# A change to a kernel

A Trainium2 kernel in raw Bass. Each change is traced through the code before it is run; then its result is given, and at the end why.

## The inputs

From the reference program:

~~~python
kernel_name = 'mk_decoder_preln_d1_seqx_r8_d09ab9'
~~~

The reference program's inputs, by name, type and shape:

~~~text
x: float32 [32, 64, 256]
ctx_512: float32 [32, 64, 64]
L0_attn_ln_q_g: float32 [256]
L0_attn_ln_q_b: float32 [256]
L0_attn_Wq: float32 [256, 256]
L0_attn_bq: float32 [256]
L0_attn_ln_kv_g: float32 [256]
L0_attn_ln_kv_b: float32 [256]
L0_attn_Wkv: float32 [256, 512]
L0_attn_bkv: float32 [512]
L0_attn_ln_h_g: float32 [16]
L0_attn_ln_h_b: float32 [16]
L0_attn_Wo: float32 [256, 256]
L0_attn_bo: float32 [256]
L0_xattn_Wq: float32 [2048, 256]
L0_xattn_w_kc_q: float32 [16, 128, 192]
L0_xattn_w_kc_kv: float32 [16, 128, 64]
L0_xattn_W_qr: float32 [16, 192, 64]
L0_xattn_W_kr: float32 [16, 64, 64]
L0_xattn_Wo: float32 [256, 2048]
L0_ffn_Wr: float32 [256, 8]
L0_ffn_Wg: float32 [8, 256, 256]
L0_ffn_Wu: float32 [8, 256, 256]
L0_ffn_Wd: float32 [8, 256, 256]
~~~

## The kernel

This version passes the check below. Parts that the changes do not touch are left out, as marked.

~~~python
from contextlib import ExitStack, contextmanager
from itertools import islice
import numpy as np
import concourse.bass as bass
from concourse import mybir
F32 = mybir.dt.float32
F32R = mybir.dt.float32r
I32 = mybir.dt.int32
ALU = mybir.AluOpType
ACT = mybir.ActivationFunctionType
AX = mybir.AxisListType.X
EPS = 1e-5
B, S, D = 32, 64, 256
P = 128
NT = B * S // P
KD = D // P
H, HD = 16, 16
NP = H // 2
VW = 2 * HD + 2
XH, XK, XC, XQ = 16, 128, 64, 192
HQ = XQ // 2
E, F = 8, 256
KF = F // P
def constants():
# ... lines 25 to 54 left out
    c["before"] = np.tile((i[None, :] < i[:, None]).astype(np.float64).reshape(1, -1), (P, 1))
# ... lines 56 to 70 left out
class Program:
# ... lines 72 to 77 left out
        self.last = {}
# ... lines 79 to 100 left out
    def do(self, engine, fn, after=(), name=None):
# ... lines 102 to 104 left out
    def dma(self, channel, fn, after=(), name=None, engine="sync"):
# ... lines 106 to 110 left out
    def named(self, name, done):
        if name:
            self.last[name] = done
            if self.trips[-1] > 1:
                self.inside.add(name)
        return done
    def add(self, engine, fn, after, counter):
        after = [self.ref(a) if isinstance(a, str) else a for a in after] + self.gate.pop(engine, [])
# ... lines 119 to 128 left out
    def value(self, d, k):
        if isinstance(d, Carried):
# ... lines 131 to 135 left out
            assert self.base(c, k) >= 1, "a wait for a register's value needs to be positive"
# ... lines 137 to 144 left out
    def emit(self):
        with self.nc.Block() as block:
            for engine, segments in self.queues.items():
                def body(e, segments=segments):
                    known = {}
                    for k, steps in enumerate(segments):
                        if not steps:
                            continue
                        waits = [[v for a in after for v in self.value(a, k)] for _, after, _ in steps]
                        if self.trips[k] == 1:
                            self.run(e, steps, waits, None, known)
# ... lines 156 to 161 left out
                        with e.Fori(0, self.trips[k]) as i:
                            self.run(e, steps, waits, i, dict(known))
                {"tensor": block.tensor, "vector": block.vector, "scalar": block.scalar,
                 "gpsimd": block.gpsimd, "sync": block.sync}[engine](body)
    def run(self, e, steps, waits, i, known):
        moving = {}
        for (fn, _, counter), w in zip(steps, waits):
# ... lines 169 to 187 left out
def decoder(nc, a, const_dram, const_at, out, phases=3):
    ctx = ExitStack()
    with ctx:
        pr = Program(nc, ctx)
        T = lambda fn, after=(), name=None: pr.do("tensor", fn, after, name)
        V = lambda fn, after=(), name=None: pr.do("vector", fn, after, name)
        A = lambda fn, after=(), name=None: pr.do("scalar", fn, after, name)
        G = lambda fn, after=(), name=None: pr.do("gpsimd", fn, after, name)
        ctx.enter_context(nc.allow_non_contiguous_dma(reason="small parameter vectors"))
        bank = [ctx.enter_context(nc.psum_tensor(f"bank{i}", [P, 512], F32)) for i in range(8)]
# ... lines 198 to 200 left out
        C = lambda name: cst[:, const_at[name][0]:const_at[name][1]]
# ... lines 202 to 217 left out
        ex = [keep(f"ex{i}", [P, 512]) for i in range(2)]
# ... lines 219 to 221 left out
        ident = C("ident")
        s1 = Space(nc, keep.at)
        yr = [Space(nc, s1.at)("yr0", [P, 2, 512])]
# ... lines 225 to 245 left out
        wo1 = s1("wo1", [P, KD, D])
        borow = s1("borow", [P, D])
        qT = [s1(f"qT{i}", [P, 2, 256]) for i in range(2)]
        kbd = [s1(f"kbd{i}", [P, 2, 4, P]) for i in range(2)]
# ... lines 250 to 252 left out
        aT = s1("aT", [P, KD, 256])
# ... lines 254 to 268 left out
        woT = Space(nc, third)("woT", [P, XH, D])
# ... lines 270 to 303 left out
        def mm(e, o, l, r, start, stop):
            return e.matmul(o, l, r, start=start, stop=stop, skip_group_check=True)
# ... lines 306 to 330 left out
        dwo = pr.dma("wo1", lambda e, i: e.dma_start(wo1[:, :, :], a["L0_attn_Wo"].rearrange("(k p) n -> p k n", p=P)))
# ... lines 332 to 342 left out
        A(lambda e, i: e.activation(sel[:, :, :], C("sel").rearrange("p (x c) -> p x c", x=4)[0:16], ACT.Copy), [dcst], "sel")
        A(lambda e, i: e.activation(selp[:, :, :], C("sel").rearrange("p (x c) -> p x c", x=4)[0:16], ACT.Copy, scale=-1.0), [dcst], "selp")
        zero = [G(lambda e, i, t=t: e.memset(t[:, :, :], 0.0)) for t in (vbd[0], vbd[1])]
        for t in (vbd[0], vbd[1]):
            G(lambda e, i, t=t: e.tensor_copy(
                t[:, :, :].rearrange("p b (n w) -> p (b n) w", w=VW)[:, :, 2 * HD:VW],
                C("half").rearrange("p (o w) -> p o w", o=1).broadcast_to([P, 4 * NP, 2])), [dcst, zero[-1]], "vones")
        def projection_weights():
# ... lines 351 to 363 left out
            def bias_rows(e, i):
                for k in range(KD):
                    mm(e, bank[4][:, 0:D], bwide[:, 0, k, :], w1[:, k, 0:D], k == 0, k == KD - 1)
                for k in range(KD):
                    last = mm(e, bank[5][:, :], bwide[:, 1, k, :], w1[:, k, D:3 * D], k == 0, k == KD - 1)
                return last
            t = T(bias_rows, ["bwide", dw[0], dw[-1]])
            V(lambda e, i: e.tensor_tensor(crow[:, 0:D], bank[4][:, 0:D], brow[:, 0:D], ALU.add), [t, dbr[-1]])
            t = V(lambda e, i: e.tensor_tensor(crow[:, D:3 * D], bank[5][:, :], brow[:, D:3 * D], ALU.add), name="crow")
# ... lines 373 to 375 left out
        def output_bias():
            def value_bias_T(e, i):
                for k in range(KD):
                    last = e.transpose(bank[6][:, k * P:(k + 1) * P], crow[:, 2 * D + k * P:2 * D + (k + 1) * P], ident)
                return last
            t = T(value_bias_T, ["crow", dcst])
            t = A(lambda e, i: e.activation(cvT[:, :, :], bank[6][:, 0:2 * P].rearrange("p (k c) -> p k c", k=KD), ACT.Copy), [t])
            def out_bias(e, i):
                for k in range(KD):
                    last = mm(e, bank[7][:, 0:D], cvT[:, k, :], wo1[:, k, :], k == 0, k == KD - 1)
                return last
            t = T(out_bias, [t, dwo])
            V(lambda e, i: e.tensor_tensor(borow[:, :], bank[7][:, 0:D], brow[:, 3 * D:4 * D], ALU.add), [t], "borow")
        def layer_norm(tag, xs, n, self_attn, after):
            for t in range(n):
                V(lambda e, i, t=t: e.bn_stats(stat[:, t, :], xs(t)(i)), list(after) + ["mv"], "stat")
# ... lines 392 to 395 left out
            if self_attn:
                V(lambda e, i: e.tensor_scalar(small[:, 0:2], var, 1.0 + EPS, EPS * EPS, ALU.mult, ALU.add), ["mv", "rstd"])
                u = V(lambda e, i: e.tensor_scalar(small[:, 2:4], var, EPS, None, ALU.add), ["mv"])
# ... lines 399 to 402 left out
            else:
                u = V(lambda e, i: e.tensor_scalar(small[:, 0:n], var, EPS, None, ALU.add), ["mv", "rstd"])
                G(lambda e, i: e.tensor_tensor(rstd[:, 0:n], small[:, 0:n], C("power")[:, 4:4 + n], ALU.pow), [u, "xhat"], "rstd")
            def scale():
                for t in range(n):
                    V(lambda e, i, t=t: e.tensor_scalar(xhat[:, t, :], xs(t)(i), mv[:, t, 0:1], rstd[:, t:t + 1],
                                                        ALU.subtract, ALU.mult), ["rstd", "xhatT"], "xhat")
            return scale
        def normed(blk, c):
            yield from idle(6)
            scale = layer_norm("self", lambda t: tiles(lambda i: 2 * blk(i) + t, 1), 2, True, [dx0, dx1[-1]] if blk(0) > 1 else [dx0])
            yield from idle(3)
            scale()
        def normed_T(c):
            at = slice(256 * c, 256 * c + 256)
            yield from idle(1)
            def xhat_T(e, i):
                for k in range(KD):
                    for t in range(2):
                        last = e.transpose(bank[0][:, k * 256 + t * P:k * 256 + (t + 1) * P], xhat[:, t, k * P:(k + 1) * P], ident)
                return last
            T(xhat_T, ["xhat", "bank0", dcst], "xhatT")
            src = bank[0][:, :].rearrange("p (k n) -> p k n", k=KD)
            A(lambda e, i: e.activation(xth[:, :, at], src, ACT.Copy), ["xhatT", f"proj{c}"], "xth")
            V(lambda e, i: e.tensor_tensor(xtl[:, :, at], src, xth[:, :, at].bitcast(F32), ALU.subtract), ["xth", f"proj{c}"], "bank0")
            pr.named(f"xt{c}", pr.last["bank0"])
            V(lambda e, i: e.tensor_copy(hrow[c][:, 0:2], top[:, 2:4]), ["hrow_read"])
            V(lambda e, i: e.tensor_scalar(hrow[c][:, 2:4], rstd[:, 2:4], 4.0, None, ALU.mult), ["rstd", "hrow_read"], f"hrow{c}")
            pr.named("hstd", pr.last[f"hrow{c}"])
        cols = lambda c, t: slice(256 * c + t * P, 256 * c + (t + 1) * P)
        def project_rotate(c):
            yield from idle(5)
            for t in range(2):
                def qk(e, i, t=t):
                    o = bank[1 + t]
                    for k in range(KD):
                        last = mm3(e, o[:, :], xth[:, k, cols(c, t)], xtl[:, k, cols(c, t)],
                                   w1h[:, k, 0:512], w1l[:, k, 0:512], k == 0, False)
                    return last
                def bias(e, i, t=t):
                    mm(e, bank[1 + t][:, :], onesr[0:1, :], crh[0:1, :], False, False)
                    return mm(e, bank[1 + t][:, :], onesr[0:1, :], crl[0:1, :], False, True)
                T(qk, [f"xt{c}", f"bank{1 + t}", "w1l"])
                T(bias, ["crow_split"], "qk")
                A(lambda e, i, t=t: e.activation(qkb[:, t, :], bank[1 + t][:, :], ACT.Copy), ["qk", "rot_g", "rot_v"], f"bank{1 + t}")
                pr.named("qkb", pr.last[f"bank{1 + t}"])
                yield from idle(2 - t)
            pair = qkb[:, :, :].rearrange("p t (h f two) -> p (t h) f two", f=8, two=2)
            ev, od = pair[:, :, :, 0], pair[:, :, :, 1]
            yp = yr[c][:, :, :].rearrange("p t (h f two) -> p (t h) f two", f=8, two=2)
            cc = C("rotc").rearrange("p (o f) -> p o f", o=1).broadcast_to([P, 64, 8])
            ss = C("rots").rearrange("p (o f) -> p o f", o=1).broadcast_to([P, 64, 8])
            pv = [q[:, :].rearrange("p (h f) -> p h f", f=8) for q in prod]
            G(lambda e, i: e.tensor_tensor(pv[2], ev, ss, ALU.mult), ["qkb", "rot_g"], "p2")
            V(lambda e, i: e.tensor_tensor(pv[3], od, cc, ALU.mult), ["qkb", "rot_g"], "p3")
            G(lambda e, i: e.tensor_tensor(yp[:, :, :, 1], pv[2], pv[3], ALU.add), ["p2", "p3", f"ynT{c}"], "rot_g")
# ... lines 459 to 461 left out
            V(lambda e, i: e.tensor_tensor(yp[:, :, :, 0], pv[0], pv[1], ALU.subtract), ["p0", "p1", f"ynT{c}"], "rot_v")
        def head_norm(c):
# ... lines 464 to 469 left out
            y3 = yr[c][:, :, :].rearrange("p t (h d) -> p (t h) d", d=HD)
            wide = lambda v: v[:, :].rearrange("p (h o) -> p h o", o=1).broadcast_to([P, 64, HD])
            V(lambda e, i: e.tensor_reduce(hsum[:, :], y3, AX, ALU.add), ["rot_v", "rot_g"], "hsum")
            yield
            V(lambda e, i: e.scalar_tensor_tensor(y3, wide(hsum), -1.0 / HD, y3, ALU.mult, ALU.add), ["hsum"], "centred")
            yield
            A(lambda e, i: e.activation(sq[:, :, :], yr[c][:, :, :], ACT.Square), ["centred", "hss"], "sq")
            T(vv, [f"xt{c}", "bank1"], f"proj{c}")
            yield
            for b in range(4):
                r, t = slice(64 * (b % 2), 64 * (b % 2) + 64), b // 2
                for h2 in range(2):
                    u = A(lambda e, i, b=b, r=r, t=t, h2=h2: e.activation(
                        vbd[c][64 * h2:64 * h2 + 64, b, :].rearrange("p (n w) -> p n w", w=VW)[:, :, HD * h2:HD * h2 + HD],
                        bank[1][r, t * D:(t + 1) * D].rearrange("p (n h d) -> p n h d", n=NP, h=2)[:, :, h2, :], ACT.Copy),
                        [f"proj{c}", f"av{c}", "vones"], "bank1")
            pr.named(f"values{c}", u)
            V(lambda e, i: e.tensor_reduce(hvar[:, :], sq[:, :, :].rearrange("p t (h d) -> p (t h) d", d=HD), AX, ALU.add), ["sq", "yn"], "hss")
            for t in range(2):
                V(lambda e, i, t=t: e.tensor_scalar(hvar[:, 32 * t:32 * t + 32], hvar[:, 32 * t:32 * t + 32], hrow[c][:, t:t + 1], EPS,
                                                    ALU.mult, ALU.add), ["hss", f"hrow{c}"], "hvar")
            yield
            V(lambda e, i: e.tensor_scalar(newton[:, :].bitcast(I32), hvar[:, :].bitcast(I32), 1, None, ALU.logical_shift_right), ["hvar"], "guess")
            V(lambda e, i: e.tensor_scalar(half_v[:, :], hvar[:, :], -0.5, None, ALU.mult), ["hvar"], "half_v")
            V(lambda e, i: e.tensor_scalar(hstd[:, :].bitcast(I32), newton[:, :].bitcast(I32), -1.0, float(0x5f3759df), ALU.mult, ALU.add),
              ["guess"], "root")
            for n in range(3):
                V(lambda e, i: e.tensor_tensor(newton[:, :], hstd[:, :], hstd[:, :], ALU.mult), ["root"], "n1")
                V(lambda e, i: e.tensor_tensor(newton[:, :], newton[:, :], half_v[:, :], ALU.mult), ["n1", "half_v"], "n2")
                V(lambda e, i: e.scalar_tensor_tensor(hstd[:, :], newton[:, :], 1.5, hstd[:, :], ALU.add, ALU.mult), ["n2"], "root")
                if n == 1:
                    yield
            for t in range(2):
                V(lambda e, i, t=t: e.tensor_scalar(hstd[:, 32 * t:32 * t + 32], hstd[:, 32 * t:32 * t + 32], hrow[c][:, 2 + t:3 + t], None,
                                                    ALU.mult), ["root"], "hscale")
            pr.named("hrow_read", pr.last["hscale"])
            V(lambda e, i: e.tensor_tensor(y3, y3, wide(hstd), ALU.mult), ["hscale", "sq"], "yn")
            yield
            for t in range(2):
                def yn_T(e, i, t=t):
                    for n in range(4):
                        last = e.transpose(bank[0][:, n * P:(n + 1) * P], yr[c][:, t, n * P:(n + 1) * P], ident)
                    return last
                T(yn_T, ["yn", "bank0"], f"ynT{c}")
                A(lambda e, i, t=t: e.activation(
                    qT[c][:, :, t * P:(t + 1) * P], bank[0][:, 0:256].rearrange("p (t n) -> p t n", t=2), ACT.Identity,
                    bias=hcol[:, 1:2], scale=hcol[:, 0:1]), [f"ynT{c}", f"scores{c}", dh[-1]])
                for h2 in range(2):
                    u = A(lambda e, i, t=t, h2=h2: e.activation(
                        kbd[c][:, :, 2 * t:2 * t + 2, 64 * h2:64 * h2 + 64],
                        bank[0][:, 256:512].rearrange("p (t b l) -> p t b l", t=2, b=2), ACT.Identity,
                        bias=kcol[:, h2, 1:2], scale=kcol[:, h2, 0:1]), [f"ynT{c}", f"scores{c}", "kcol"], f"keys{c}")
                pr.named("bank0", u)
                yield
        def softmax_steps(j, s, scale, tb, mrow, free=()):
            p2 = j % 2
            def step_copy():
                A(lambda e, i: e.activation(ssb[p2][:, :], bank[s][:, :], ACT.Copy), [f"S{s}", f"ssbT{p2}"], f"ssb{p2}")
            def step_T():
                def go(e, i):
                    for n in range(4):
                        last = e.transpose(bank[tb][:, n * P:(n + 1) * P], ssb[p2][:, n * P:(n + 1) * P], ident)
                    return last
                T(go, [f"ssb{p2}", "maxs"], f"ssbT{p2}")
                V(lambda e, i: e.tensor_reduce(maxs[:, :], bank[tb][:, :].rearrange("p (n l) -> p n l", l=64), AX, ALU.max),
                  [f"ssbT{p2}", "mlow"], "maxs")
                V(lambda e, i: e.tensor_copy(mhl[:, 0:8], maxs[:, :]), ["maxs", "maxTT"], "mhigh")
                V(lambda e, i: e.tensor_tensor(mhl[:, 8:16], maxs[:, :], mhl[:, 0:8].bitcast(F32), ALU.subtract), ["mhigh"], "mlow")
            def step_maxT():
                T(lambda e, i: e.transpose(mrow, mhl[:, :].bitcast(F32), ident), ["mlow", "maxT"] + list(free), "maxTT")
                V(lambda e, i: e.tensor_copy(maxT[:, :], mrow), ["maxTT", "shift"], "maxT")
            def step_shift():
                def go(e, i):
                    for n in range(4):
                        last = mm(e, bank[s][:, n * P:(n + 1) * P], sel[:, n, :], maxT[:, :], False, n == 3)
                    return last
                T(go, ["maxT", f"ssb{p2}", "sel"], "shift")
                A(lambda e, i: e.activation(ex[p2][:, :], bank[s][:, :], ACT.Exp, scale=scale), ["shift", f"pv{p2}"], f"ex{p2}")
            return step_copy, step_T, step_maxT, step_shift
        def weighted_values(j, c):
            def go(e, i):
                for tt in range(2):
                    for b in range(4):
                        n = tt * 4 + j
                        last = mm(e, bank[6 + b // 2][64 * (b % 2):64 * (b % 2) + 64, n * VW:(n + 1) * VW],
                                  ex[j % 2][:, (tt * 4 + b) * 64:(tt * 4 + b + 1) * 64],
                                  vbd[c][:, b, n * VW:(n + 1) * VW], True, True)
                return last
            T(go, [f"ex{j % 2}", f"values{c}", "an"], f"pv{j % 2}")
            pr.named(f"av{c}", pr.last[f"pv{j % 2}"])
        def attention(c):
            def scores(j):
                def go(e, i):
                    for tt in range(2):
                        for b in range(4):
                            r = slice(32 * j, 32 * j + 32)
                            last = mm(e, bank[3 + j % 2][:, (tt * 4 + b) * 64:(tt * 4 + b + 1) * 64],
                                      kbd[c][r, tt, b, :], qT[c][r, tt, b * 64:(b + 1) * 64],
                                      tt == 0 and b == 0, tt == 1 and b == 3)
                    return last
                T(go, [f"keys{c}", f"ex{j % 2}"], f"S{3 + j % 2}")
                pr.named(f"scores{c}", pr.last[f"S{3 + j % 2}"])
            steps = [softmax_steps(j, 3 + j % 2, 0.25, 5, bank[6][0:16, NP * VW:NP * VW + P]) for j in range(4)]
            yield
            scores(0)
            steps[0][0]()
            yield
            for j in range(4):
                steps[j][1]()
                if j:
                    weighted_values(j - 1, c)
                if j < 3:
                    scores(j + 1)
                    steps[j + 1][0]()
                steps[j][2]()
                yield
                steps[j][3]()
                yield
        def attention_out(blk, c):
            yield from idle(1)
            weighted_values(3, c)
            yield
            for t in range(2):
                o4 = bank[6 + t][:, 0:NP * VW].rearrange("p (n w) -> p n w", w=VW)
                V(lambda e, i, t=t, o4=o4: e.reciprocal(rden[:, t, :].rearrange("p (n w) -> p n w", w=2), o4[:, :, 2 * HD:VW]),
                  [f"av{c}", "an"], "rden")
                V(lambda e, i, t=t, o4=o4: e.tensor_tensor(
                    an[:, t, :].rearrange("p (n h d) -> p n h d", n=NP, h=2),
                    o4[:, :, 0:2 * HD].rearrange("p n (h d) -> p n h d", h=2),
                    rden[:, t, :].rearrange("p (n h o) -> p n h o", n=NP, o=1).broadcast_to([P, NP, 2, HD]), ALU.mult),
                  ["rden", "anT"], "an")
            two = tiles(lambda i: 2 * blk(i), 2)
            G(lambda e, i: e.tensor_tensor(two(i).rearrange("p (t d) -> p t d", t=2), two(i).rearrange("p (t d) -> p t d", t=2),
                                           borow[:, :].rearrange("p (o d) -> p o d", o=1).broadcast_to([P, 2, D]), ALU.add),
              ["borow", f"keys{c}"], "xb")
            yield
            def an_T(e, i):
                for k in range(KD):
                    for t in range(2):
                        last = e.transpose(bank[0][:, k * 256 + t * P:k * 256 + (t + 1) * P], an[:, t, k * P:(k + 1) * P], ident)
                return last
            T(an_T, ["an", "bank0"], "anT")
            A(lambda e, i: e.activation(aT[:, :, :], bank[0][:, :].rearrange("p (k n) -> p k n", k=KD), ACT.Copy), ["anT", "attn_out"], "aT")
            pr.named("bank0", pr.last["aT"])
            yield
            def proj_out(e, i):
                for t in range(2):
                    for k in range(KD):
                        last = mm(e, bank[2][:, t * 256:(t + 1) * 256], aT[:, k, t * P:(t + 1) * P], wo1[:, k, :], k == 0, k == KD - 1)
                return last
            T(proj_out, ["aT", "bank2"], "attn_out")
            yield
            V(lambda e, i: e.tensor_tensor(two(i), bank[2][:, :], two(i), ALU.add), ["attn_out", "xb"], "bank2")
        def interleave(*parts):
            parts = list(parts)
            while parts:
                for g in list(parts):
                    try:
                        next(g)
                    except StopIteration:
                        parts.remove(g)
        def chain(*parts):
            for g in parts:
                yield from g
        def idle(n):
            for _ in range(n):
                yield
        def period(b, of=None, **beside):
            of = of or (lambda n: lambda i: n)
            has = lambda n: 0 <= n < NT // 2
            parts = [attention(b % 2)] if has(b) else []
            if has(b - 1):
                parts.append(attention_out(of(b - 1), (b - 1) % 2))
            if has(b + 2):
                parts.append(normed_T((b + 2) % 2))
                parts.append(project_rotate((b + 2) % 2))
            if has(b + 1):
                parts.append(head_norm((b + 1) % 2))
            if has(b + 3):
                parts.append(normed(of(b + 3), (b + 3) % 2))
            interleave(*parts, *beside.values())
        def fold_in(n, free, mms, evacs, after=(), over=(), name=None):
            t = T(lambda e, i: mms(e, bank[n]), [free, dst[-1]] + list(after))
            for eng, f in evacs(bank[n]):
                t = (A if eng == "A" else V)(f, [t] + list(over))
            pr.named(free, t)
            return pr.named(name, t)
        def folded_queries():
            for hp in range(NP):
                for k in range(KD):
                    def mms(e, o, hp=hp, k=k):
                        for g in range(2):
                            last = mm(e, o[:, g * XQ:(g + 1) * XQ], wq_s[:, 2 * hp + g, k * P:(k + 1) * P], wkc_s[:, 2 * hp + g, :], True, True)
                        return last
                    def evacs(o, hp=hp, k=k):
                        src = o[:, 0:2 * XQ].rearrange("p (g t q) -> p g t q", g=2, t=2)
                        at = lambda w: w[:, k, :, 2 * hp * HQ:(2 * hp + 2) * HQ].rearrange("p t (g q) -> p g t q", g=2)
                        return [("A", lambda e, i: e.activation(at(wbh), src, ACT.Copy)),
                                ("V", lambda e, i: e.tensor_tensor(at(wbl), src, at(wbh).bitcast(F32), ALU.subtract))]
                    fold_in(1 + k, f"bank{1 + k}", mms, evacs, over=["proj1", "keys1", "rot_g", "rot_v", "xb"], name="folded")
                yield
        def transposed_keys():
            for g8 in range(8):
                def mms(e, o, g8=g8):
                    for h in range(4):
                        last = e.transpose(o[0:XC, h * HQ:(h + 1) * HQ], wqr_s[:, (g8 // 2) * 4 + h, g8 % 2, :], ident[0:HQ, 0:HQ])
                    return last
                fold_in(1, "bank1", mms, lambda o, g8=g8: [("A", lambda e, i: e.activation(wqrT[:, g8, :], o[0:XC, 0:4 * HQ], ACT.Copy))])
                yield
            for g in range(2):
                def mms(e, o, g=g):
                    for h in range(8):
                        last = e.transpose(o[0:XC, h * 64:(h + 1) * 64], wkr_s[:, 8 * g + h, :], ident[0:XC, 0:XC])
                    return last
# ... lines 684 to 689 stand in the diff
                    for h in range(2):
# ... lines 691 to 700 stand in the diff
            yield
            for c in range(2):
                def go(e, i, c=c):
                    for k in range(KD):
                        for t in range(2):
                            last = e.transpose(bank[0][:, k * 256 + t * P:k * 256 + (t + 1) * P], xhat[:, 2 * c + t, k * P:(k + 1) * P], ident)
                    return last
                at = slice(256 * c, 256 * c + 256)
                T(go, ["xhat", "bank0"], "xhatT")
                src = bank[0][:, :].rearrange("p (k n) -> p k n", k=KD)
                A(lambda e, i, at=at, src=src: e.activation(xth[:, :, at], src, ACT.Copy), ["xhatT", "proj0", "proj1"], "xth")
                V(lambda e, i, at=at, src=src: e.tensor_tensor(xtl[:, :, at], src, xth[:, :, at].bitcast(F32), ALU.subtract), ["xth"], "xtl")
                pr.named("bank0", pr.last["xtl"])
                yield
        period(-3)
        projection_weights()
        period(-2)
        output_bias()
        period(-1)
        period(0)
        with pr.loop(2):
            for b in (1, 2):
                period(b, lambda n: lambda i: 2 * i + n)
# ... lines 724 to 731 stand in the diff
                pr.dma(f"raw{n % 3}", lambda e, i, w=w, name=name: e.dma_start(
                    raw[n % 3][:, w, :, :], a[name][n].rearrange("(k p) f -> p k f", p=P)), list(after) + [f"split{n % 3}", f"wd{n - 3}"])
        def expert_split(n, w, after=()):
            hi, lo = ((wgh, wgl), (wuh, wul), (wdh, wdl))[w]
            A(lambda e, i: e.activation(hi[:, n, :, :], raw[n % 3][:, w, :, :], ACT.Copy), [f"raw{n % 3}"] + list(after), "whigh")
            done = (G if w < 2 else V)(lambda e, i: e.tensor_tensor(
                lo[:, n, :, :], raw[n % 3][:, w, :, :], hi[:, n, :, :].bitcast(F32), ALU.subtract),
                ["whigh"] + list(after), f"split{n % 3}" if w < 2 else f"wd{n}")
            if w < 2:
                pr.named(f"we{n}", done)
        if phases >= 2:
            bi = [0]
            def fold(mms, evacs):
                n = bi[0] % 8
                bi[0] += 1
                return fold_in(n, f"fb{n}", mms, evacs)
# ... lines 748 to 750 left out
            for j in range(3):
                for two in range(2):
                    def mms(e, o, j=j, two=two):
                        for n in range(4):
                            g8 = 4 * two + n
                            h = (g8 // 2) * 4 + j
                            last = mm(e, o[:, n * P:(n + 1) * P], wqrT[:, g8, j * P:(j + 1) * P],
                                      wkrT[:, h:h + 2, :].rearrange("p h d -> p (h d)"), True, True)
                        return last
                    def evacs(o, j=j, two=two):
                        res = []
                        for h in (j, j + 1):
                            src = o[:, :].rearrange("p (g t x d) -> p g t x d", g=2, t=2, x=2)[:, :, :, h - j, :]
                            at = slice(64 * (h % 2), 64 * (h % 2) + 64)
                            for lo, hi in rows[h, j]:
                                for t in range(2):
                                    to, tile = (slice(64 * t, 64 * t + 64), 2) if j == 1 else (slice(lo, hi), t)
                                    res.append(("A", lambda e, i, lo=lo, hi=hi, t=t, to=to, tile=tile, src=src, at=at, h=h: e.activation(
                                        wqk[to, 2 * two:2 * two + 2, h // 2, tile, at], src[lo:hi, :, t, :], ACT.Copy)))
                        return res
                    pr.gate.setdefault("scalar", []).append(pr.last["wqk0"])
                    fold(mms, evacs)
            for g in range(4):
                def mms(e, o, g=g):
                    for q in range(2):
                        for h2 in range(2):
                            h = 4 * g + 2 * q + h2
                            last = mm(e, o[64 * h2:64 * h2 + 64, q * D:(q + 1) * D], wkv_s[:, h, :], woT[:, h, :], True, True)
                    return last
                fold(mms, lambda o, g=g: [("A", lambda e, i: e.activation(
                    wop[:, 2 * g:2 * g + 2, :], o[:, :].rearrange("p (q n) -> p q n", q=2), ACT.Copy))])
            pr.barrier()
            cv = a["ctx_512"].rearrange("b l d -> l b d")
            def context_load(blk):
                for h in range(2):
                    def go(e, i, h=h):
                        f = blk(i)
                        src = cv[:, f * 8:f * 8 + 8, :] if isinstance(f, int) else cv[:, bass.ds(f * 8, 8), :]
                        return e.dma_start(ctxs[64 * h:64 * h + 64, :, :], src)
                    pr.dma("ctx", go, ["kvt"])
            def context(blk):
# ... lines 792 to 796 left out
                G(lambda e, i: e.tensor_tensor(kvr[:, :, :], kvr[:, :, :], kvt[:, :, :], ALU.add), ["kv_c", "kvt"], "kvr")
# ... lines 798 to 803 left out
            def context_diag_T():
                def go(e, i):
                    for b in range(8):
                        last = e.transpose(bank[6 + b // 4][:, (b % 4) * P:(b % 4 + 1) * P], kvbd[:, b, :], ident)
                    return last
                T(go, ["kvbd", "xtl", "maxT", "x_cross"], "kvbdT_ps")
                for n in range(2):
                    A(lambda e, i, n=n: e.activation(kvbdT[:, 4 * n:4 * n + 4, :], bank[6 + n][:, :].rearrange("p (b c) -> p b c", c=P), ACT.Copy),
                      ["kvbdT_ps", "S2", "S3"], "kvbdT")
            def norm_vectors(blk, after):
                layer_norm("cross", lambda t: tiles(lambda i: 4 * blk(i) + t, 1), 4, False, after)()
            def norm_T(k, half):
                at, o = slice(256 * half, 256 * half + 256), bank[7][:, 256:512]
                def go(e, i):
                    for t in range(2):
                        last = e.transpose(o[:, t * P:(t + 1) * P], xhat[:, 2 * half + t, k * P:(k + 1) * P], ident)
                    return last
# ... lines 821 to 823 left out
            def queries(beside):
                def half_products(g, j):
                    n = (3 * g + j) % 2
                    for half in range(2):
                        def go(e, i, half=half):
                            for k in range(KD):
                                lo = (4 * HQ * g) + P * j
                                last = mm3(e, bank[2 * half + n][:, :], wbh[:, k, half, lo:lo + P], wbl[:, k, half, lo:lo + P],
                                           xth[:, k, :], xtl[:, k, :], k == 0, k == KD - 1)
                            return last
# ... lines 834 to 841 left out
                    add = V if j == 1 or g == 3 and j == 2 else G
                    for half, (first, second, op) in enumerate(((0, 1, ALU.subtract), (2, 3, ALU.add))):
                        parts = [(slice(0, P), rope[r][half][:, :])] if j != 1 else [
# ... lines 845 to 849 left out
                def latents(g, pair):
                    o = bank[4 + pair]
                    def go(e, i):
                        own, shared = rope[(3 * g + 2 * pair) % 6], rope[(3 * g + 1) % 6]
                        for tile, moving in enumerate((own[0], own[1], shared[pair])):
                            last = mm(e, o[:, :], wqk[:, g, pair, tile, :], moving[:, :], tile == 0, tile == 2)
                        return last
# ... lines 857 to 872 left out
            def cross_attention():
                def scores(b):
                    s = 2 + b % 2
                    T(lambda e, i: mm(e, bank[s][:, :], kvbdT[:, b, :], qc[:, :, b * 64:(b + 1) * 64], True, True),
                      ["qb0", "qb1", "kvbdT", f"ex{b % 2}", "rm0", "rm1"], f"S{s}")
                def sums(b):
                    def go(e, i):
                        for q in range(4):
                            last = mm(e, bank[4][:, 2 * q:2 * q + 2], ex[b % 2][:, q * P:(q + 1) * P], C("half"), True, True)
                        return last
# ... lines 883 to 894 left out
                def spread_b(b):
                    n = b % 2
                    def go(e, i):
                        for q in range(4):
                            last = mm(e, bank[5][:, q * P:(q + 1) * P], selp[:, q, :], invT[:, :], True, True)
                        return last
# ... lines 901 to 907 left out
                steps = [softmax_steps(b, 2 + b % 2, 1.0, 6, bank[7][0:16, 0:P], ["xtl", "x_cross"]) for b in range(8)]
# ... lines 909 to 935 left out
            def cross_out(blk, t, o, free, whole):
                ready = pr.ref(f"cn{(2 * t + 1) % 2}")
                one = tiles(lambda i: 4 * blk(i) + t, 1)
                for part in range(2):
                    mine = range(part * NP // 2, (part + 1) * NP // 2)
                    first, last_one = (0, NP - 1) if whole else (mine[0], mine[-1])
                    def go(e, i, mine=mine, first=first, last_one=last_one):
                        for n in mine:
                            last = mm(e, o, qc[:, n, t * P:(t + 1) * P], wop[:, n, :], n == first, n == last_one)
                        return last
# ... lines 946 to 972 left out
            def block2(blk, nxt):
                def beside(n):
# ... lines 975 to 988 left out
        if phases >= 3:
            def norm3(blk):
                return layer_norm("ffn", lambda t: tiles(lambda i: 4 * blk(i) + t, 1), 4, False, [])
            def norm3_T():
                for k in range(KD):
                    def go(e, i, k=k):
                        for t in range(4):
                            last = e.transpose(bank[6 + k][:, t * P:(t + 1) * P], xhat[:, t, k * P:(k + 1) * P], ident)
                        return last
# ... lines 998 to 1019 left out
            def route_top():
                mine = ew[:, :, :].rearrange("p t (i o) -> p t i o", o=1).broadcast_to([P, 4, E, E])
                other = ew[:, :, :].rearrange("p t (o j) -> p t o j", o=1).broadcast_to([P, 4, E, E])
                before = C("before").rearrange("p (o i j) -> p o i j", o=1, j=E).broadcast_to([P, 4, E, E])
# ... lines 1024 to 1032 left out
            def gate_up(n):
                p2 = n % 2
                for f in range(KF):
                    for w, (hi, lo) in enumerate(((wgh, wgl), (wuh, wul))):
                        def go(e, i, f=f, w=w, hi=hi, lo=lo):
                            for k in range(KD):
                                last = mm3(e, bank[2 * w + f][:, :], hi[:, n, k, f * P:(f + 1) * P], lo[:, n, k, f * P:(f + 1) * P],
                                           xth[:, k, :], xtl[:, k, :], k == 0, k == KD - 1)
                            return last
# ... lines 1042 to 1050 left out
            def down(n, blk):
                p2 = n % 2
                for half in range(2):
                    def go(e, i, half=half):
                        for t in range(2):
                            for k in range(KF):
                                tt = 2 * half + t
                                at = slice(tt * P, (tt + 1) * P)
                                last = mm3(e, bank[4 + half][:, t * D:(t + 1) * D], hhh[p2][:, k, at], hhl[p2][:, k, at],
                                           wdh[:, n, k, :], wdl[:, n, k, :], k == 0, k == KF - 1)
                        return last
                    T(go, [f"hh{p2}_0", f"hh{p2}_1", f"acc{half}", f"wd{n}"], f"down{p2}")
                    for t in range(2):
                        tt = 2 * half + t
# ... lines 1065 to 1120 left out
def kernel(**inputs):
# ... lines 1122 to 1130 left out
    parts, at, n = [], {}, 0
# ... lines 1132 to 1140 left out
~~~

## The check

Each version is built for the chip and then run in the instruction-level simulator with its race detector on. The run must end, and the outputs must be finite and agree with the reference within bounds. A version can fail by a data race, a semaphore race, a deadlock, NaN or inf, wrong values, a read of memory that it has not written, or a refusal by the build. The simulator fills memory that was never written with NaN and refuses most reads of bytes that still belong to an earlier tile.

## Change 1, to the kernel above

~~~diff
--- before.py
+++ after.py
@@ -684,6 +684,10 @@
                 fold_in(1, "bank1", mms, lambda o, g=g: [("A", lambda e, i: e.activation(
                     wkrT[:, 8 * g:8 * g + 8, :], o[0:XC, :].rearrange("p (h d) -> p h d", d=XC), ACT.Copy))])
                 yield
+        def copy_of(to, source, vector):
+            if vector:
+                return lambda e, i: e.tensor_copy(to, source)
+            return lambda e, i: e.activation(to, source, ACT.Copy)
         def transposed_output():
             for g in range(8):
                 def mms(e, o, g=g):
@@ -691,10 +695,14 @@
                         for t in range(2):
                             last = e.transpose(o[:, (h * 2 + t) * P:(h * 2 + t + 1) * P], wo_s[:, t, (2 * g + h) * P:(2 * g + h + 1) * P], ident)
                     return last
-                fold_in(1, "bank1", mms, lambda o, g=g: [("A", lambda e, i: e.activation(
-                    woT[:, 2 * g:2 * g + 2, :], o[:, :].rearrange("p (h n) -> p h n", h=2), ACT.Copy))], over=["folded"])
-                yield
+                n = 1 + 2 * (g % 2)
+                fold_in(n, f"bank{n}", mms, lambda o, g=g: [("V" if g % 2 else "A", copy_of(
+                    woT[:, 2 * g:2 * g + 2, :], o[:, :].rearrange("p (h n) -> p h n", h=2), g % 2))],
+                    after=["ex0", "ex1"], over=["folded"])
+                if g % 2:
+                    yield
         def first_norm():
+            yield from idle(4)
             scale = layer_norm("cross", lambda t: tiles(lambda i: t, 1), 4, False, [])
             yield from idle(2)
             scale()
@@ -724,8 +732,8 @@
         keys, queries_in = transposed_keys(), folded_queries()
         period(5, beside=chain(idle(4), islice(keys, 6)))
         period(6, beside=chain(idle(4), keys))
-        period(7, beside=chain(idle(1), islice(queries_in, 3), idle(1), queries_in))
-        period(8, beside=transposed_output(), also=first_norm())
+        period(7, beside=chain(idle(1), islice(queries_in, 3), idle(1), queries_in), also=first_norm())
+        period(8, beside=transposed_output())
         pr.barrier()
         def expert_load(n, after=()):
             for w, name in enumerate(["L0_ffn_Wg", "L0_ffn_Wu", "L0_ffn_Wd"]):
~~~

### Trace

1. Hunks in order.
 - `copy_of(to, source, vector)` is new and returns a vector `tensor_copy` or a scalar `activation` Copy.
 - `transposed_output` alternates `n = 1 + 2 * (g % 2)`, so banks 1 and 3, names "bank1" and "bank3". Odd g is evacuated on vector, `after=["ex0", "ex1"]` is added, and it yields once per two g.
 - `first_norm` gets `idle(4)` in front.
 - Period 7 receives `also=first_norm()` and period 8 loses it. Touched by the move: `xhat`, `xth`, `xtl`, `stat`, `mv`, `small`, `rstd`, bank 0.

2. Is `also=` accepted? `def period(b, of=None, **beside)` takes any keyword, and `interleave(*parts, *beside.values())` runs them all. Period 7 therefore interleaves attention(1), attention_out(6, 0), the folded queries and `first_norm`. NT is 32·64/128 = 16, so `has` covers 0..7. For b = 7, `has(8)`, `has(9)` and `has(10)` are false, so no `normed`, `normed_T`, `project_rotate` or `head_norm` runs beside them. Only `first_norm` touches the layer-norm buffers in this period.

3. Closures. `fold_in(n, ...)` has its own n, so `lambda e, i: mms(e, bank[n])` keeps the right bank. `evacs(bank[n])` is called at once, and `copy_of` binds `to` and `source` as arguments. For g = 0: bank 1, scalar, woT[:, 0:2]. For g = 1: bank 3, vector, woT[:, 2:4]. For g = 7: bank 3, vector, woT[:, 14:16]. Every pair of heads is written once.

4. Is the vector copy legal? The source is fp32 PSUM `o[:, :]` seen as [128, 2, 256], and the destination is woT[:, 2g:2g+2, :], also [128, 2, 256] in SBUF. The Trainium skill allows VectorE to read PSUM, and there is one tensor input. If woT is a float32r tensor, a vector copy into such a tensor already occurs in `tensor_copy(mhl[:, 0:8], maxs[:, :])`. The operand is legal.

5. Bank 3: who used it last? Attention writes `bank[3 + j % 2]`: scores and shift for j = 0 and 2 use bank 3, and j = 1 and 3 use bank 4. The last read of bank 3 is the exp, `A(... ex[p2] ... ["shift", f"pv{p2}"], f"ex{p2}")`, which for j = 2 is "ex0". Period 7 is exhausted before period 8 is traced, so "ex0" names that exp of block 7. The T of g = 1 waits for it through `after`. The earlier `step_copy` read on scalar precedes "shift", because the shift matmul waits `f"ssb{p2}"`. Nothing was printed as setting "bank3" earlier. How `ref` treats an unset name is left out, but period −3 already meets unset names such as "xhatT" and "hrow_read" ahead of their first definition. Bank 3 is covered by ex0.

6. Bank 3 reuse: g = 3 waits "bank3", which `pr.named(free, t)` set to the vector evacuation of g = 1; g = 5 and 7 follow alike. Bank 1 at g = 0 waits "bank1", set by the last folded query's vector subtract. That subtract waited on the scalar copy, since `t = (A if ...)(f, [t] + over)` rebinds t. So no bank is read by one engine while TensorE writes it. attention_out(7) in period 8 uses banks 0, 2, 6 and 7, disjoint from 1 and 3.

7. The faster issue order in period 8. Now g = 0, 1 come at round 0; g = 2, 3 at round 1 after `weighted_values`; g = 4, 5 at round 2; g = 6, 7 at round 3 after `an_T`. So all woT writes are traced before `proj_out` at round 4 reads aT and wo1, whereas before, g = 4..7 came after it. Could woT share bytes with aT, wo1, borow, vbd[1] or ex1? `woT = Space(nc, third)(...)` is 16·256·4 = 16 KiB, and the line that sets `third` is left out. The printed hint is `over=["folded"]`, which points at bytes used by the folded queries, finished in period 7. No printed line shows an overlap with attention-output buffers; this stays open but unsupported.

8. Does moving odd evacuations to vector lose scalar queue order over woT's old bytes? The T waits "ex0" and "ex1", the last scalar operations of attention(7), so earlier scalar work is done. "folded" is a vector operation that followed its scalar partner. TensorE's earlier reads precede the transposes, whose completion the evacuation awaits; the skill states that matmuls complete in program order.

9. `first_norm` input. It reads x tiles 0..3, blocks 0 and 1, finished in `attention_out` inside the loop's first trip (b = 1 and 2; i = 0, `2 * i + n`). In period 7 the writes go to block 6, tiles 12 and 13. The vector's final add is named "bank2", the `qk` matmul traced after it waits "bank2", and later vector operations waited on TensorE many times, so the reads are ordered and the values final.

10. Layer-norm buffers. `bn_stats` waits "mv". `small[:, 0:n]` waits "mv" and "rstd". The gpsimd pow waits u and "xhat". The last reader of `rstd[:, 2:4]` is the `hrow` scale of block 7 in period 5, earlier on vector than u, on whose later count pow waits. `xhat` writes wait "rstd" and "xhatT", the latter from period 5. No stale read appears.

11. `xth` and `xtl`: the copy waits "proj0" and "proj1". The last projection is block 7, `T(vv, ...)` in `head_norm(1)` during period 6, so both names stand for final reads. The bias and qk matmuls precede vv on TensorE. The subtract waits "xth", which includes the read of the scalar result. For c = 1 the first wait is "bank0", named from `xtl`.

12. Bank 0 in period 7. attention_out(6) issues `an_T` at round 3 and names "bank0" from aT. `first_norm` reaches layer_norm at round 4, scale at round 6 and its transposes at rounds 7 and 8, waiting "bank0". In period 8 `an_T` waits "bank0", now the `xtl` of c = 1. The chain is unbroken.

13. Could extra memory be live in period 7 where `xhat` tiles 2 and 3 fall? `xhat` with four tiles is also used in the cross phase, where wbh/wbl and `xth` are live too, and in the ffn phase. Its declaration is left out; no printed line places staging data there.

14. Deadlock: each wait in periods 7 and 8 names an operation traced earlier, so no cycle arises there. The "xtl" and "xhat" names later consumed by `context_diag_T` come before `pr.barrier()` as before.

15. Weighing: no fault follows from the printed lines. The riskiest access is TensorE into bank 3 at g = 1, closed by `after=["ex0", "ex1"]`; the residue is the unseen placement of woT with all its writes now ahead of `proj_out`. The forecast is a pass.

Verdict before the run: it passes the check (chance of passing: 78 in 100).

### Result

The version passed the check.

## Why change 1 passed

A near version failed with a data race:

~~~text
PsumBankConflict: PSUM bank conflict (core 0): DVE READ(bank1) and the earlier PE WRITE(bank1) both use PSUM bank 1, partitions 0-31, and nothing orders them: the earlier instruction is PE instruction #1288 and engine DVE is only synchronized with PE instructions through #1284.
Prior Instruction I-1410 :  PE Matmult out=[dt.float32@bank1_set+384:[[512, 128], [1, 128]]] in=[dt.float32@cst_50_set:[[1784, 128], [1, 128]], dt.float32@wo_s_120_set+2432:[[4096, 128], [1, 128]]] start_tensor_calc=True stop_tensor_calc=True is_transpose=True tile_size=(128, 128) tile_position=(0, 0)  update:S[done_tensor]++1
[cut]
~~~

From that version to this one (the hunks that bear on the fault; 11 others are left out):

~~~diff
--- before.py
+++ after.py
@@ -606,13 +612,13 @@
             A(lambda e, i: e.activation(aT[:, :, :], bank[0][:, :].rearrange("p (k n) -> p k n", k=KD), ACT.Copy), ["anT", "attn_out"], "aT")
             pr.named("bank0", pr.last["aT"])
-            yield from idle(2)
+            yield
             def proj_out(e, i):
                 for t in range(2):
                     for k in range(KD):
-                        last = mm(e, bank[1][:, t * 256:(t + 1) * 256], aT[:, k, t * P:(t + 1) * P], wo1[:, k, :], k == 0, k == KD - 1)
+                        last = mm(e, bank[2][:, t * 256:(t + 1) * 256], aT[:, k, t * P:(t + 1) * P], wo1[:, k, :], k == 0, k == KD - 1)
                 return last
-            T(proj_out, ["aT", "bank1"], "attn_out")
-            yield
-            V(lambda e, i: e.tensor_tensor(two(i), bank[1][:, :], two(i), ALU.add), ["attn_out", "xb"], "bank1")
+            T(proj_out, ["aT", "bank2"], "attn_out")
+            yield
+            V(lambda e, i: e.tensor_tensor(two(i), bank[2][:, :], two(i), ALU.add), ["attn_out", "xb"], "bank2")
         def interleave(*parts):
             parts = list(parts)
@@ -686,8 +696,12 @@
                             last = e.transpose(o[:, (h * 2 + t) * P:(h * 2 + t + 1) * P], wo_s[:, t, (2 * g + h) * P:(2 * g + h + 1) * P], ident)
                     return last
-                fold_in(1, "bank1", mms, lambda o, g=g: [("A", lambda e, i: e.activation(
-                    woT[:, 2 * g:2 * g + 2, :], o[:, :].rearrange("p (h n) -> p h n", h=2), ACT.Copy))], over=["folded"])
-                yield
+                n = 1 + 2 * (g % 2)
+                fold_in(n, f"bank{n}", mms, lambda o, g=g: [("V" if g % 2 else "A", copy_of(
+                    woT[:, 2 * g:2 * g + 2, :], o[:, :].rearrange("p (h n) -> p h n", h=2), g % 2))],
+                    after=["ex0", "ex1"], over=["folded"])
+                if g % 2:
+                    yield
         def first_norm():
+            yield from idle(4)
             scale = layer_norm("cross", lambda t: tiles(lambda i: t, 1), 4, False, [])
             yield from idle(2)
@@ -718,9 +731,8 @@
                 period(b, lambda n: lambda i: 2 * i + n)
         keys, queries_in = transposed_keys(), folded_queries()
-        period(5, beside=chain(idle(6), islice(keys, 2)))
-        period(6, beside=chain(idle(3), islice(keys, 2), idle(1), islice(keys, 2)))
-        period(7, beside=chain(islice(queries_in, 5), idle(1), queries_in))
-        weighted_values(3, 1)
-        period(8, beside=chain(keys, transposed_output()), also=first_norm())
+        period(5, beside=chain(idle(4), islice(keys, 6)))
+        period(6, beside=chain(idle(4), keys))
+        period(7, beside=chain(idle(1), islice(queries_in, 3), idle(1), queries_in), also=first_norm())
+        period(8, beside=transposed_output())
         pr.barrier()
         def expert_load(n, after=()):
~~~

The easiest place to break is a bank that the folds share with the output projection, as in the near version's period 8. `proj_out` writes in one round, and the vector add that reads its result and names the bank comes a `yield` later. A fold into the same bank between them would wait only for the bank's older name.

The near version did this. `proj_out` wrote `bank[1]` in round 5, counting from 0; the start of that version's `attention_out` is not printed, and the round is inferred from its printed tail and from periods 6 and 7, whose `idle` steps leave round 5 free. Six of the ten key steps were spent, so `chain(keys, transposed_output())` gave four keys in rounds 0 to 3, g = 0 in round 4 and g = 1 in round 5, after `proj_out`. "bank1" then still named g = 0's evacuation.

I-1410 reads `wo_s` at 2432 = 2048 + 3·128, which is t = 1, g = 1, h = 1. PE #1288 is four transposes past #1284, likely the last matmul of `proj_out`, which the add awaits through "attn_out".

Here `proj_out` uses `bank[2]`, and `n = 1 + 2 * (g % 2)` gives only banks 1 and 3. `after=["ex0", "ex1"]` orders bank 3 behind attention's exps. `first_norm` reaches bank 0 in rounds 7 and 8 of period 7, after `an_T` in round 3 has its evacuation named.

The deciding rule is the message's: two engines may not use one bank in the same 32-partition quadrant unless something orders them. The PSUM page also names the collision.

On a chip. No chip run of this version is shown, and a pass in the simulator leaves that open.

The trace in hindsight. The forecast was right. Step 6 decided it: "disjoint from 1 and 3" is the fact that keeps the near version's pair apart, and step 5 orders bank 3.

Step 5 is false in a detail: "period −3 already meets unset names such as "xhatT" and "hrow_read"". `period(-3)` runs only `normed`, so "xhatT" is met there; in the printed lines "hrow_read" is first met in `normed_T`, in `period(-2)`. The conclusion that unset names occur before still stands. Step 14 is also false in a detail: `context_diag_T` waits "kvbd", "xtl", "maxT" and "x_cross", so of the two names it consumes only "xtl", not "xhat"; both are still set before `pr.barrier()`.

Steps 7 and 13 rested on left-out placements of `woT` and `xhat`; the passing run settles both for the simulator only. The trace did not ask what a fold into `proj_out`'s own bank between its write and read would do. In period 7 the folded queries do use bank 2, and the second `idle(1)` of their chain leaves round 4, where `proj_out` writes it, free.

To carry over. When a change spreads interleaved work over more PSUM banks, list each bank that another generator writes before a `yield` and names free only after it. Check by round that no fold takes that bank in the gap.
